# A change to a kernel

A Trainium2 kernel in Tile. Each change is traced through the code before it is run; then its result is given, and at the end why.

## The inputs

The reference program's inputs, by name, type and shape:

~~~text
L0_attn_x: float32 [4, 512, 256]
L0_attn_Wq_down: float32 [256, 48]
L0_attn_q_norm_w: float32 [48]
L0_attn_Wq_up: float32 [48, 2048]
L0_attn_Wq_rope: float32 [256, 1024]
L0_attn_Wkv_down: float32 [256, 64]
L0_attn_kv_norm_w: float32 [64]
L0_attn_Wk_up: float32 [64, 2048]
L0_attn_Wv_up: float32 [64, 2048]
L0_attn_Wk_rope: float32 [256, 1024]
L0_attn_Wout: float32 [2048, 256]
L0_ffn_gate_w: float32 [16, 256]
L0_ffn_W1: float32 [16, 176, 256]
L0_ffn_W2: float32 [16, 256, 176]
L0_ffn_W3: float32 [16, 176, 256]
L0_ffn_Ws1: float32 [352, 256]
L0_ffn_Ws2: float32 [256, 352]
L0_ffn_Ws3: float32 [352, 256]
L0_c: float32 [4, 256]
L0_wmod: float32 [256, 1536]
~~~

## The kernel

This version passes the check below. Parts that the changes do not touch are left out, as marked.

~~~python
from collections import deque
from contextlib import ExitStack
import numpy as np
import concourse.bass as bass
import concourse.tile as tile
from concourse import mybir
from concourse.bass import ts
from concourse.masks import make_identity
from concourse._compat import with_exitstack
F32 = mybir.dt.float32
I32 = mybir.dt.int32
AF = mybir.ActivationFunctionType
ALU = mybir.AluOpType
AX = mybir.AxisListType
PSUM = bass.MemoryType.PSUM
DRAM = bass.MemoryType.DRAM
P = 128
B, S, D = 4, 512, 256
NT = S // P
KD = D // P
H, HD, RD = 16, 128, 64
NPAIR = H // 2
DQ, DKV = 48, 64
E, I = 16, 176
NG, TOPG, TOPK = 4, 2, 4
SH = 2 * I
NB = B * NT
T = B * S
I2 = I // 2
NFS = (SH + P - 1) // P
LASTS = SH - (NFS - 1) * P
LAG = 2
CAP = T + P
XS = E * CAP + P
NTILE = (T * TOPK + E * (P - 1)) // P
EARLY = -((E * (P - 1) - (T - S) * TOPK) // P)
ROW = D + 2
NOWHERE = 1 << 20
BIG = 2.0**60
TINY = 2.0**-120
LN_EPS = 1e-5
RMS_EPS = 1e-6
ROUTE_STEPS = 2
AHEAD = 3
MW = (3, 7)
THETA = 10000.0
SCALE = (HD + RD) ** -0.5
SWAP = [i ^ 1 for i in range(32)]
@with_exitstack
def adaln_block(ctx: ExitStack, tc: tile.TileContext, a: dict):
    nc = tc.nc
    const = ctx.enter_context(tc.tile_pool(name="const", bufs=1))
    ident = const.tile([P, P], F32, name="ident")
    make_identity(nc, ident)
    x = const.tile([P, B * NT, D], F32, name="x")
    gw = const.tile([P, KD, E], F32, name="gw")
    before = const.tile([P, E, E], F32, name="before")
    tie = const.tile([P, E, E], F32, name="tie")
    tri = const.tile([P, P], F32, name="tri")
    ones = const.tile([P, P], F32, name="ones")
    kth = const.tile([P, TOPK, E], F32, name="kth")
    first = const.tile([P, E], F32, name="first")
    number = const.tile([P, 1], F32, name="number")
    dest = const.tile([P, NB, TOPK, 2], I32, name="dest")
    modT = const.tile([P, 4, B], F32, name="modT")
    run = const.tile([P, E], F32, name="run")
    half = const.tile([P, 2 * NT], F32, name="half")
    nc.vector.memset(half, -0.5)
    dram = ctx.enter_context(tc.tile_pool(name="dram", bufs=1, space=DRAM))
    xs = dram.tile([XS, ROW], F32, name="xs")
    ys = dram.tile([T * TOPK, D], F32, name="ys")
    modd = dram.tile([B, 4, D], F32, name="modd")
    h2d = dram.tile([B, P, KD, S], F32, name="h2d")
    tabs = [dram.tile([n, 2], I32, name=f"tab{i}") for i, n in enumerate((EARLY, NTILE - EARLY))]
    used = dram.tile([1, E], I32, name="used")
    rdd = dram.tile([B * NPAIR, 2 * NT, P], F32, name="rdd")
    fill = const.tile([P, ROW], F32, name="fill")
    taken = const.tile([P, E], F32, name="taken")
    psum = ctx.enter_context(tc.tile_pool(name="psum", bufs=2, space=PSUM))
    one = ctx.enter_context(tc.tile_pool(name="one", bufs=1))
    mw0 = ctx.enter_context(tc.tile_pool(name="mw0", bufs=MW[0]))
    x_dram = a["x"].rearrange("b (t p) d -> p (b t) d", p=P)
    out_dram = a["out"].rearrange("b (t p) d -> p (b t) d", p=P)
    def rsqrt(out, var, n):
        nc.gpsimd.tensor_tensor(out, var, half[:, 0:n], ALU.pow)
    def norm(pool, b, name, tag, out):
        st = pool.tile([P, NT, 6], F32, tag="st", name=f"st_{name}")
        mv = pool.tile([P, NT, 2], F32, tag="mv", name=f"mv_{name}")
        for t in range(NT):
            nc.vector.bn_stats(st[:, t, :], x[:, b * NT + t, :])
            nc.vector.bn_aggr(mv[:, t, :], st[:, t, :])
            yield
        ve = pool.tile([P, NT], F32, tag="ve", name=f"ve_{name}")
        nc.vector.tensor_scalar(ve, mv[:, :, 1], LN_EPS, None, ALU.add)
        rs = pool.tile([P, NT], F32, tag="rs", name=f"rs_{name}")
        rsqrt(rs, ve, NT)
        nb = pool.tile([P, NT], F32, tag="nb", name=f"nb_{name}")
        xn = pool.tile([P, NT, D], F32, tag=tag, name=f"xn_{name}")
        out.append(xn)
        yield LAG
        nc.vector.scalar_tensor_tensor(nb, mv[:, :, 0], -1.0, rs, ALU.mult, ALU.mult)
# ... lines 102 to 110 left out
    def spread(b):
        rows[b] = one.tile([P, 3, D], F32, tag="rows", name=f"rows_{b}")
        nc.sync.dma_start(rows[b], modd[b : b + 1, 0:3, :].to_broadcast([P, 3, D]))
    def rank(name, s, n, out):
        r = one.tile([P, NT, n], F32, tag="rk", name=f"rk_{name}")
        out.append(r)
        step = min(NT, 2 * E * E // n**2)
        for t in range(0, NT, step):
            shape = [P, step, n, n]
            sj = s[:, t : t + step].unsqueeze(2).to_broadcast(shape)
            si = s[:, t : t + step].unsqueeze(3).to_broadcast(shape)
            gr = one.tile(shape, F32, tag="gr", name=f"gr_{name}_{t}")
            nc.vector.tensor_tensor(gr, sj, si, ALU.subtract)
            if n > NG:
                yield
            nc.vector.tensor_tensor(
                gr, gr, tie[:, 0:n, 0:n].unsqueeze(1).to_broadcast(shape), ALU.is_gt
            )
            if n > NG:
                yield
            nc.vector.tensor_reduce(r[:, t : t + step], gr, AX.X, ALU.add)
            yield
    def scatter(row, to, b):
        def go():
            i = nc.gpsimd.indirect_dma_start(
                out=xs[:, :], out_offset=bass.IndirectOffsetOnAxis(ap=to, axis=0),
                in_=row, in_offset=None, bounds_check=XS - 1, oob_is_err=False,
            )
            tc.declare_no_dep(i.ins, group="scatter", reason="each row is written once")
            tc.add_to_no_dep_group("scatter", i.ins)
            tc.declare_no_dep(i.ins, group="pad", reason="those rows are no token's")
            if b == B - 1:
                tc.add_to_no_dep_group("late", i.ins)
        return go
    def route(b):
        xn = []
        yield from norm(one, b, f"f{b}", "xn", xn)
        xn = xn[0]
        h2T = one.tile([P, KD, S], F32, tag="h2T", name=f"h2T_{b}")
        engine = nc.gpsimd if b < B - 1 else nc.vector
        for t in range(NT):
            engine.tensor_tensor(xn[:, t, :], xn[:, t, :], rows[b][:, 2, :], ALU.mult)
            engine.tensor_tensor(xn[:, t, :], xn[:, t, :], rows[b][:, 1, :], ALU.add)
            yield LAG if t == NT - 1 else 0
        for k in range(KD):
            pt = psum.tile([P, S], F32, tag="st", bufs=4, name=f"pf_{b}_{k}")
            for t in range(NT):
                nc.tensor.transpose(pt[:, ts(t, P)], xn[:, t, ts(k, P)], ident)
            yield
            nc.scalar.copy(h2T[:, k, :], pt)
            yield LAG * k
        nc.scalar.dma_start(h2d[b], h2T)
        pg = psum.tile([P, NT, E], F32, tag="st", bufs=4, name=f"pgate_{b}")
        for t in range(NT):
            for k in range(KD):
                nc.tensor.matmul(
                    pg[:, t, :], h2T[:, k, ts(t, P)], gw[:, k, :],
                    start=(k == 0), stop=(k == KD - 1),
                )
        yield
        s = one.tile([P, NT, E], F32, tag="s", name=f"s_{b}")
        if b < B - 1:
# ... lines 173 to 175 left out
            nc.vector.reciprocal(s, s)
        else:
            nc.scalar.activation(s, pg, AF.Sigmoid)
            yield
            nc.vector.tensor_scalar(s, s, BIG, None, ALU.mult)
        gs = one.tile([P, NT, NG], F32, tag="gs", name=f"gs_{b}")
        nc.vector.tensor_reduce(gs, s.rearrange("p t (g e) -> p t g e", g=NG), AX.X, ALU.max)
        gm = []
        yield from rank(f"g{b}", gs, NG, gm)
        gm = gm[0]
        nc.vector.tensor_scalar(gm, gm, float(TOPG), None, ALU.is_lt)
        ms = one.tile([P, NT, E], F32, tag="ms", name=f"ms_{b}")
# ... lines 188 to 192 left out
        r = []
        yield from rank(f"e{b}", ms, E, r)
        r = r[0]
        sel = one.tile([P, NT, E], F32, tag="sel", name=f"sel_{b}")
        nc.vector.tensor_scalar(sel, r, float(TOPK), None, ALU.is_lt)
        yield LAG
        pp = psum.tile([P, NT, E], F32, tag="st", bufs=4, name=f"ppos_{b}")
        nc.tensor.matmul(pp, tri, sel, start=True, stop=False)
        nc.tensor.matmul(
            pp, ones, run.unsqueeze(1).to_broadcast([P, NT, E]), start=False, stop=False
        )
        for t in range(NT - 1):
            nc.tensor.matmul(
                pp[:, t + 1 :, :], ones, sel[:, t, :].unsqueeze(1).to_broadcast([P, NT - 1 - t, E]),
                start=False, stop=(t == NT - 2),
            )
        yield
        sums = one.tile([P, E], F32, tag="sums", name=f"sums_{b}")
        nc.vector.tensor_reduce(sums, sel.rearrange("p t e -> p e t"), AX.X, ALU.add)
        nc.vector.tensor_tensor(run, run, sums, ALU.add)
        if b == B - 1:
            yield from schedule(1)
        yield
        sv = one.tile([P, NT, 2, E], F32, tag="sv", name=f"sv_{b}")
# ... lines 217 to 220 left out
        tot = one.tile([P, NT], F32, tag="tot", name=f"tot_{b}")
        nc.vector.tensor_reduce(tot, sel, AX.X, ALU.add)
        rt = one.tile([P, NT], F32, tag="rt", name=f"rt_{b}")
# ... lines 224 to 227 left out
        yield
        shape = [P, NT, TOPK, E]
        eq = one.tile(shape, F32, tag="eq", name=f"eqk_{b}")
        nc.vector.tensor_tensor(
            eq, r.unsqueeze(2).to_broadcast(shape), kth.unsqueeze(1).to_broadcast(shape),
            ALU.is_equal,
        )
        yield
        sw = one.tile([P, NT, TOPK], F32, tag="sw", name=f"sw_{b}")
        to = dest[:, b * NT : (b + 1) * NT]
        for i in range(2):
            m = one.tile(shape, F32, tag="gr", name=f"mk_{b}_{i}")
            nc.vector.tensor_tensor(
                m, eq, sv[:, :, i, :].unsqueeze(2).to_broadcast(shape), ALU.mult
            )
            nc.vector.tensor_reduce(
# ... lines 244 to 246 left out
        si = one.tile([P, NT, TOPK], I32, tag="si", name=f"si_{b}", bufs=2)
# ... lines 248 to 250 left out
        for t, k2 in [(t, k2) for t in range(NT) for k2 in range(0, TOPK, 2)] + [(None, None)]:
# ... lines 252 to 256 left out
            if b < B - 1:
                tag = ("hr", "eq", "hr", "gr")[2 * (t % 2) + k2 // 2]
                h = one.tile([P, 2, ROW], F32, tag=tag, name=f"hr_{b}_{t}_{k2}", bufs=2 if tag == "hr" else 1)
            else:
                h = late_rows[t][:, k2 : k2 + 2, :]
            nc.scalar.copy(h[:, :, 0:D], xn[:, t, :].unsqueeze(1).to_broadcast([P, 2, D]))
            nc.vector.tensor_copy(h[:, :, D:].bitcast(I32), to[:, t, k2 : k2 + 2, :])
            filled.append([scatter(h[:, k, :], si[:, t, k2 + k : k2 + k + 1], b) for k in range(2)])
            yield "scatter"
        if b == B - 2:
            yield from schedule(0)
    def schedule(late):
        n_tiles = NTILE - EARLY if late else EARLY
        pn = psum.tile([P, E], F32, tag="st", bufs=4, name=f"pn_{late}")
        nc.tensor.matmul(pn, ones, run, start=True, stop=True)
        yield
        def small(name, w, dt=F32):
            return one.tile([P, w], dt, tag=f"sch_{name}", name=f"{name}_{late}")
        v = nc.vector
        ni = small("ni", E, I32)
        if late:
            ui = small("ui", E, I32)
            v.tensor_tensor(ui, pn, first, ALU.add)
        v.tensor_scalar(ni, pn, float(P - 1) if late else 0.0, None, ALU.add)
        v.tensor_scalar(ni, ni, 7, None, ALU.arith_shift_right)
        n = small("n", E)
# ... lines 283 to 285 left out
        m = one.tile([P, E, E], F32, tag="m", name=f"m_{late}")
# ... lines 287 to 321 left out
    def pad(g):
        _, v = nc.values_load_multi_w_load_instructions(
            used[:, ts(g, NT)], engines=[mybir.EngineType.SP], min_val=0, max_val=E * CAP,
            skip_runtime_bounds_check_because="at most T tokens choose an expert",
        )
        for i, r in enumerate(v):
            to = xs[bass.ds(r, P), :]
            to = bass.AP(to.tensor, to.offset, to.ap, dep_tracking_offset=(NT * g + i) * CAP * ROW)
            d = nc.sync.dma_start(to, fill)
            tc.declare_no_dep(d.ins, group="scatter", reason="these rows are no token's")
            tc.declare_no_dep(d.ins, group="early", reason="early tiles hold tokens alone")
            tc.add_to_no_dep_group("pad", d.ins)
            tc.add_to_no_dep_group("late", d.ins)
# ... lines 335 to 338 left out
    with ExitStack() as actx:
        aw = actx.enter_context(tc.tile_pool(name="aw", bufs=1))
        big = actx.enter_context(tc.tile_pool(name="big", bufs=2))
        tmp = actx.enter_context(tc.tile_pool(name="tmp", bufs=2))
        wdown = aw.tile([P, KD, DKV + DQ], F32, name="wdown")
        wqr = aw.tile([P, KD, H * RD], F32, name="wqr")
        wkr = aw.tile([P, KD, H * RD], F32, name="wkr")
        rope = aw.tile([P, 2, S], F32, name="rope")
        wqk = aw.tile([P, NPAIR, P], F32, name="wqk")
        cq = aw.tile([P, NT, P], F32, name="cq")
        wvo = aw.tile([P, NPAIR, D], F32, name="wvo")
        qn = aw.tile([DQ, 1], F32, name="qn")
        kvn = aw.tile([P, 1], F32, name="kvn")
        cT = aw.tile([P, KD, B], F32, name="cT")
        sc = aw.tile([P, KD, B], F32, name="sc")
        kb = [aw.tile([P, 2, S], F32, name=f"kb{i}") for i in range(2)]
        ckT = aw.tile([P, S], F32, name="ckT")
        wm = a["wmod"].rearrange("(k p) n -> p k n", p=P)
        room = tmp.tile([P, 4, KD, 2 * D], F32, tag="et", name="room", bufs=1)
        wmod = [room[:, i] for i in range(3)]
        wk = room[:, 3].rearrange("p k n -> p (k n)").rearrange("p (h r) -> p h r", r=DKV)
        wq = one.tile([P, H, DQ], F32, tag="h2T", name="wq")
        wv = [one.tile([P, H // 2, DKV], F32, tag="hr", name=f"wv{i}", bufs=2) for i in range(2)]
        wo = tmp.tile([P, H, D], F32, tag="a", name="wo")
# ... lines 363 to 380 left out
        def rest():
            for i in range(2):
                nc.sync.dma_start(wmod[1 + i], wm[:, :, (2 + 2 * i) * D : (4 + 2 * i) * D])
            for b in range(1, B):
                nc.sync.dma_start(x[:, ts(b, NT), :], x_dram[:, ts(b, NT), :])
            nc.sync.dma_start(gw, a["gw"].rearrange("(k p) n -> p k n", p=P))
            for t, n in ((before, "before"), (tie, "tie"), (tri, "tri"), (ones, "ones"), (kth, "kth"), (first, "first"), (number, "number"), (dest, "dest")):
                nc.sync.dma_start(t, a[n])
        def modulate():
            nc.scalar.activation(sc, cT, AF.Silu)
            pm = psum.tile([P, 4, B], F32, tag="st", bufs=4, name="pm")
            for m in range(4):
                for k in range(KD):
                    nc.tensor.matmul(
                        pm[:, m, :], wmod[0][:, k, ts(m, P)], sc[:, k, :],
                        start=(k == 0), stop=(k == KD - 1),
                    )
            nc.vector.tensor_copy(modT, pm)
            nc.vector.tensor_scalar(modT[:, 2:4, :], modT[:, 2:4, :], 1.0, None, ALU.add)
        def absorb():
            for g in range(2):
                pq = psum.tile([DQ, NPAIR, DKV], F32, tag="st", bufs=4, name=f"pwqk_{g}")
                for i in range(NPAIR):
                    nc.tensor.matmul(
                        pq[:, i, :], wq[:, g * NPAIR + i, :], wk[:, g * NPAIR + i, :],
                        start=True, stop=True,
                    )
                nc.vector.tensor_scalar(
                    wqk[0:DQ, ts(g, NPAIR // 2), :].rearrange("p j (i r) -> p (j i) r", i=2),
                    pq, qn, SCALE, ALU.mult, ALU.mult,
                )
        def gates():
            for g in range(NPAIR // 2):
                pv = psum.tile([P, 2, D], F32, tag="st", bufs=4, name=f"pwvo_{g}")
                for i in range(2):
                    for s in range(2):
                        h = 4 * g + 2 * i + s
                        nc.tensor.matmul(
                            pv[s * 64 : (s + 1) * 64, i, :], wv[h // NPAIR][:, h % NPAIR, :], wo[:, h, :], start=True, stop=True,
                        )
                yield
                nc.vector.tensor_scalar(wvo[:, ts(g, 2), :], pv, kvn, None, ALU.mult)
            mod = one.tile([B, 4, D], F32, tag="h2T", name="mod")
            for i in range(2):
                pg = psum.tile([B, 2, D], F32, tag="st", bufs=4, name=f"pg_{i}")
                for k in range(KD):
                    nc.tensor.matmul(
                        pg.rearrange("b i d -> b (i d)"), sc[:, k, :], wmod[1 + i][:, k, :],
                        start=(k == 0), stop=(k == KD - 1),
# ... lines 430 to 433 left out
            for i in (0, 3):
                yield
                g = mod[:, i]
                sign = tmp.tile([B, D], F32, tag="sign", name=f"sign_{i}", bufs=1)
# ... lines 438 to 443 left out
            nc.sync.dma_start(xs[E * CAP : XS, :], fill)
        st = {}
        def down(b):
            hT = big.tile([P, KD, S], F32, tag="hT", name=f"hT_{b}")
            d = st[b] = dict(hT=hT, qb={}, ctxT={})
            xn = []
            yield from norm(one, b, f"a{b}", "h2T" if b else "xn", xn)
            xn = xn[0]
            yield LAG
            for k in range(KD):
                pt = psum.tile([P, S], F32, tag="st", bufs=4, name=f"pt_{b}_{k}")
                for t in range(NT):
                    nc.tensor.transpose(pt[:, ts(t, P)], xn[:, t, ts(k, P)], ident)
                yield
                nc.scalar.activation(
# ... lines 459 to 461 left out
            pd = psum.tile([P, NT, DKV + DQ], F32, tag="st", bufs=4, name=f"pd_{b}")
            for t in range(NT):
                for k in range(KD):
                    nc.tensor.matmul(
                        pd[:, t, :], hT[:, k, ts(t, P)], wdown[:, k, :],
                        start=(k == 0), stop=(k == KD - 1),
                    )
            yield
            cr = one.tile([P, NT, DKV + DQ], F32, tag="cr", name=f"cr_{b}")
            nc.scalar.copy(cr, pd)
            yield
            sq = one.tile([P, NT, DKV + DQ], F32, tag="eq", name=f"sq_{b}")
            nc.vector.tensor_tensor(sq, cr, cr, ALU.mult)
            yield
            ss = one.tile([P, 2, NT], F32, tag="ss", name=f"ss_{b}")
# ... lines 477 to 481 left out
            rr = one.tile([P, 2, NT], F32, tag="rr", name=f"rr_{b}")
            rsqrt(rr.rearrange("p c t -> p (c t)"), ss.rearrange("p c t -> p (c t)"), 2 * NT)
            yield LAG
            ckv = d["ckv"] = big.tile([P, NT, 2, DKV], F32, tag="ckv", name=f"ckv_{b}")
# ... lines 486 to 495 left out
            pk = psum.tile([P, S], F32, tag="st", bufs=4, name=f"pk_{b}")
            for t in range(NT):
                nc.tensor.transpose(pk[:, ts(t, P)], ckv[:, t].rearrange("p i r -> p (i r)"), ident)
            yield
            nc.scalar.activation(ckT, pk, AF.Copy, scale=kvn)
            pc = psum.tile([P, S], F32, tag="st", bufs=4, name=f"pc_{b}")
            for t in range(NT):
                nc.tensor.transpose(pc[:, ts(t, P)], cq[:, t, :], ident)
            yield
            cqT = d["cqT"] = big.tile([P, S], F32, tag="cqT", name=f"cqT_{b}")
            nc.scalar.copy(cqT, pc)
        def keys(i):
            for s in range(2):
                r = slice(s * 64, s * 64 + 64)
                nc.gpsimd.tensor_copy(kb[i][r, s, :], ckT[r, :])
        def turned(b, j, which):
            d = st[b]
            if which == "q":
                d["qb"][j] = big.tile([P, 2, S], F32, tag="qb", name=f"qb_{b}_{j}")
            w, dst = (wqr, d["qb"][j]) if which == "q" else (wkr, kb[j % 2])
            pp = psum.tile([P, S], F32, tag="proj", name=f"pp{which}_{b}_{j}")
            for k in range(KD):
                nc.tensor.matmul(
                    pp, w[:, k, ts(j, P)], d["hT"][:, k, :], start=(k == 0), stop=(k == KD - 1)
                )
            t0 = tmp.tile([P, S], F32, tag="t0", name=f"t0{which}_{b}_{j}", bufs=1)
            nc.scalar.copy(t0, pp)
            def after():
                t1 = tmp.tile([P, S], F32, tag="t1", name=f"t1{which}_{b}_{j}", bufs=1)
                nc.gpsimd.tensor_tensor(t1, t0, rope[:, 0, :], ALU.mult)
                t2 = tmp.tile([P, S], F32, tag="t2", name=f"t2{which}_{b}_{j}", bufs=1)
                nc.vector.tensor_tensor(t2, pp, rope[:, 1, :], ALU.mult)
                t3 = tmp.tile([P, S], F32, tag="t3", name=f"t3{which}_{b}_{j}")
                nc.vector.stream_shuffle(t3, t2, SWAP)
                nc.gpsimd.tensor_tensor(dst[64:128, 0, :], t1[64:128, :], t3[64:128, :], ALU.add)
                nc.gpsimd.tensor_tensor(dst[0:64, 1, :], t1[0:64, :], t3[0:64, :], ALU.add)
            return after
        def absorbed(b, j):
            d = st[b]
            qb = d["qb"][j]
            pa = psum.tile([P, S], F32, tag="proj", name=f"pa_{b}_{j}")
            nc.tensor.matmul(pa, wqk[:, j, :], d["cqT"], start=True, stop=True)
            nc.scalar.copy(qb[0:64, 0, :], pa[0:64, :])
            nc.scalar.copy(qb[64:128, 1, :], pa[64:128, :])
        def score(b, j, slot):
            s, t = divmod(slot, NT)
            pc = psum.tile([P, S], F32, tag="st", bufs=4, name=f"psc_{b}_{j}_{slot}")
            nc.tensor.matmul(
                pc, st[b]["qb"][j][:, s, ts(t, P)], kb[j % 2][:, s, :], start=True, stop=True
            )
            return pc
        def soft(g, slot, pc):
            nm = tmp.tile([P, 1], F32, tag="nm", name=f"nm_{g}_{slot}", bufs=4)
            nc.vector.tensor_reduce(nm, pc, AX.X, ALU.max, negate=True)
            if slot == 0:
                den[g] = tmp.tile([P, 2 * NT], F32, tag="den", name=f"den_{g}", bufs=2)
                at[g] = tmp.tile([P, NT, 2, NT, NT, 32], F32, tag="a", name=f"a_{g}")
            if g < LASTP:
                e = tmp.tile([P, S], F32, tag="e", name=f"e_{g}_{slot}", bufs=4)
            else:
                e = at[g].rearrange("p l s h t j -> p (l s h t j)")[:, ts(slot, S)]
            nc.scalar.activation(e, pc, AF.Exp, bias=nm, accum_out=den[g][:, slot : slot + 1])
            es[g, slot] = e
            def after():
                s, t = divmod(slot, NT)
                if g == LASTP:
                    rd = tmp.tile([P, 1], F32, tag="rd1", name=f"rd_{g}_{slot}", bufs=4)
# ... lines 563 to 572 left out
        def move(g):
            rd = tmp.tile([P, 2 * NT], F32, tag="rd", name=f"rd_{g}", bufs=2)
            nc.vector.reciprocal(rd, den[g])
            rds[g] = rd
            et[g] = tmp.tile([P, NT, 2, NT, P], F32, tag="et", name=f"et_{g}", bufs=1)
            for q in range(NT):
                for l in range(NT):
                    nc.sync.dma_start(
                        et[g][ts(l, 32), q].rearrange("p s h n -> p (s h n)"),
                        at[g][ts(q, 32), l].rearrange("p s h t j -> p (s h t j)"),
                    )
        def everywhere(g):
            pr = psum.tile([2 * NT, P], F32, tag="st", bufs=4, name=f"prd_{g}")
            nc.tensor.transpose(pr, rds[g], ident)
            rdT = tmp.tile([2 * NT, P], F32, tag="rdT", name=f"rdT_{g}", bufs=1)
            rdb[g] = tmp.tile([P, S], F32, tag="rdb", name=f"rdb_{g}", bufs=1)
            def after():
                nc.scalar.copy(rdT, pr)
                nc.sync.dma_start(rdd[g], rdT)
                for s in range(2):
                    nc.sync.dma_start(
                        rdb[g][ts(s, 64), :],
                        rdd[g, ts(s, NT), :].rearrange("t p -> (t p)").unsqueeze(0).to_broadcast([64, S]),
                    )
            return after
        def flip(g, s, k, vector):
            pt = psum.tile([P, S], F32, tag="st", bufs=4, name=f"ptr_{g}_{s}_{k}")
            for t in range(NT):
                nc.tensor.transpose(pt[:, ts(t, P)], es[g, s * NT + t][:, ts(k, P)], ident)
            if (s, k) == (0, 0):
                et[g] = tmp.tile([P, NT, 2, NT, P], F32, tag="et", name=f"et_{g}", bufs=1)
            out = et[g][:, :, s, k, :].rearrange("p q (t j) -> p q t j", j=32)
            pt = pt.rearrange("p (t q j) -> p q t j", q=NT, j=32)
            if vector:
                nc.vector.tensor_copy(out, pt)
            else:
                nc.scalar.copy(out, pt)
        def values(g):
            b, j = pairs[g]
            d = st[b]
            cx = psum.tile([P, S], F32, tag="proj", name=f"cx_{g}")
            for k in range(NT):
                for s in range(2):
                    nc.tensor.matmul(
                        cx[s * 64 : s * 64 + 64, :].rearrange("p (q n) -> p q n", q=NT),
                        d["ckv"][:, k, 0, :], et[g][:, :, s, k, :],
                        start=(k == 0), stop=(k == NT - 1),
                    )
            def after():
                ctxT = d["ctxT"][j] = big.tile([P, S], F32, tag="ctxT", name=f"ctxT_{g}")
                out = ctxT.rearrange("p (t q j) -> p q t j", q=NT, j=32)
                v = cx.rearrange("p (q t j) -> p q t j", q=NT, j=32)
                if g == LASTP:
                    nc.vector.tensor_copy(out, v)
                else:
                    nc.vector.tensor_tensor(
                        out, v, rdb[g].rearrange("p (t q j) -> p q t j", q=NT, j=32), ALU.mult
                    )
            return after
        def project(g, t):
            b, j = pairs[g]
            d = st[b]
            if (j, t) == (0, 0):
                d["po"] = [
                    psum.tile([P, 2, D], F32, tag=f"po{t2}", bufs=1, name=f"po_{b}_{t2}")
                    for t2 in range(NT // 2)
                ]
                for po in d["po"]:
                    nc.tensor.matmul(
                        po.rearrange("p t d -> p (t d)"), wqk[64:65, 0, :],
                        wqk[64:65, 0:NT, :].rearrange("p j r -> p (j r)"), start=True, stop=False,
                    )
            t2 = t // 2
            nc.tensor.matmul(
                d["po"][t2][:, t % 2, :], d["ctxT"][j][:, ts(t, P)], wvo[:, j, :],
                start=False, stop=(j == NPAIR - 1 and t % 2 == 1),
            )
            if j == NPAIR - 1 and t % 2:
                o = one.tile([P, 2, D], F32, tag=("gr", "eq")[t2], name=f"o_{b}_{t2}")
                nc.vector.tensor_tensor(
                    o, d["po"][t2], rows[b][:, 0, :].unsqueeze(1).to_broadcast([P, 2, D]), ALU.mult
                )
                xb = x[:, b * NT + 2 * t2 : b * NT + 2 * t2 + 2, :]
                nc.gpsimd.tensor_tensor(xb, xb, o, ALU.add)
        steps = {"down": deque(), "route": deque()}
        ready = {"down": (0, None), "route": (0, None)}
        def step(kind, now, free=True, early=0):
            q = steps[kind]
            while q:
                at, held = ready[kind]
                if now + early < at or held and not free:
                    return False
                try:
                    n = next(q[0])
                    ready[kind] = (now + 1 + n, None) if isinstance(n, int) else (now + 1, n)
                    return True
                except StopIteration:
                    ready[kind] = now, None
                    q.popleft()
            return False
        def step_all(kind):
            while steps[kind]:
                step(kind, 1 << 20)
                ready[kind] = 0, None
        first_down = down(0)
        for _ in range(10):
            next(first_down)
        modulate()
        nc.gpsimd.tensor_scalar(wqr, wqr, SCALE, None, ALU.mult)
        for _ in range(4):
            next(first_down)
        turned_q = turned(0, 0, "q")
        for _ in range(3):
            next(first_down)
        turned_q()
        absorb()
        turned_k = turned(0, 0, "k")
        for _ in first_down:
# ... lines 691 to 694 left out
        rest()
        steps["route"].append(gates())
        pairs = [(b, j) for b in range(B) for j in range(NPAIR)]
        LASTP = len(pairs) - 1
        den, at, es, et, rds, rdb = {}, {}, {}, {}, {}, {}
        then_do = []
        ahead = None
        for g, (b, j) in enumerate(pairs):
            then = pairs[g + 1] if g < LASTP else None
            for slot in range(2 * NT):
                if (j, slot) == (2 if b == 0 else 0, 0) and b + 1 < B:
                    steps["down"].append(down(b + 1))
                if (j, slot) == (2, 0) and b:
                    steps["route"].append(route(b - 1))
                if (j, slot) == (6, 0):
                    spread(b)
                todo, then_do = then_do, []
                pc = ahead or score(b, j, slot)
                ahead = None
                turn = soft(g, slot, pc)
                for f in todo:
                    f()
                then_do.append(turn)
                if slot == 0 and g > 1:
                    ahead = score(b, j, 1)
                    then_do.append(values(g - 2))
                if slot == 1:
                    if j == 0:
                        keys(1)
                    if j == NPAIR - 1 and then:
                        keys(0)
                if then is not None:
# ... lines 727 to 730 left out
                    if slot == 3:
                        absorbed(*then)
                if slot == 2 and g:
                    then_do.append(everywhere(g - 1))
                if slot >= NT and g > 1:
                    project(g - 2, slot - NT)
                now = 2 * NT * g + slot
                step("down", now)
                step("route", now, slot in (0, 6, 7) or b == B - 1 and slot in (1, 5))
                if slot in (5, 7) or b == 0 and slot % 2 or b == B - 1:
                    step("route", now, False, early=1)
            if j == NPAIR - 2:
                step_all("down")
        for f in then_do:
            f()
        values(LASTP - 1)()
        step_all("route")
        for k in range(NT):
            for s in range(2):
# ... lines 750 to 754 left out
    mw = ctx.enter_context(tc.tile_pool(name="mw", bufs=MW[1]))
    mt = ctx.enter_context(tc.tile_pool(name="mt", bufs=2))
    found = {}
    def look_up(i):
        late = int(i >= EARLY)
        at = i - EARLY * late
        n = min(AHEAD, (NTILE - EARLY if late else EARLY) - at)
        _, v = nc.values_load_multi_w_load_instructions(
            tabs[late][at : at + n, :].rearrange("i c -> (i c)").unsqueeze(0),
# ... lines 764 to 771 left out
    def load(i):
        late = int(i >= EARLY)
        if i not in found:
            look_up(i)
        e, r = found.pop(i)
        pool = mw0 if i % sum(MW) < MW[0] else mw
        we = pool.tile([P, KD * 2 * I], F32, tag="we", name=f"we_{i}")
        nc.sync.dma_start(we, a["we"][bass.ds(e, 1)].rearrange("o p n -> p (o n)"))
        wl = pool.tile([I2, 2 * D], F32, tag="wl", name=f"wl_{i}")
        nc.sync.dma_start(wl, a["wl"][bass.ds(e, 1)].rearrange("o p n -> p (o n)"))
        xt = pool.tile([P, ROW], F32, tag="xt", name=f"xt_{i}")
        d = nc.sync.dma_start(xt, xs[bass.ds(r, P), :])
        if not late:
            tc.declare_no_dep(d.ins, group="late", reason="the last batch's rows come behind these")
            tc.add_to_no_dep_group("early", d.ins)
        return xt, we, wl
    def turn(xt, i):
        px = psum.tile([P, KD, P], F32, tag="st", bufs=4, name=f"px_{i}")
        for k in range(KD):
            nc.tensor.transpose(px[:, k, :], xt[:, ts(k, P)], ident)
        xT = mt.tile([P, KD, P], F32, tag="xT", name=f"xT_{i}", bufs=3)
        nc.vector.tensor_copy(xT, px)
        return xT
    def hidden(i, xT, we):
        ph = psum.tile([P, 2 * I], F32, tag="proj", name=f"ph_{i}")
        for k in range(KD):
            nc.tensor.matmul(
                ph, xT[:, k, :], we[:, k * 2 * I : (k + 1) * 2 * I],
                start=(k == 0), stop=(k == KD - 1),
            )
        g = mt.tile([P, I], F32, tag="g", name=f"g_{i}")
        nc.scalar.activation(g, ph[:, 0:I], AF.Silu)
        nc.vector.tensor_tensor(g, g, ph[:, I:], ALU.mult)
        return g
    def back(i, g):
        pg = psum.tile([I2, 2, P], F32, tag="st", bufs=4, name=f"pgT_{i}")
        for f in range(2):
            nc.tensor.transpose(pg[:, f, :], g[:, ts(f, I2)], ident)
        gT = mt.tile([I2, 2, P], F32, tag="gT", name=f"gT_{i}")
        nc.scalar.copy(gT, pg)
        return gT
    def output(i, gT, xt, we, wl):
        py = psum.tile([P, D], F32, tag=f"po{i % 2}", bufs=1, name=f"py_{i}")
        for f in range(2):
            nc.tensor.matmul(py, gT[:, f, :], wl[:, ts(f, D)], start=(f == 0), stop=(f == 1))
        y = mt.tile([P, D], F32, tag="y", name=f"y_{i}", bufs=12)
        nc.scalar.activation(y, py, AF.Copy, scale=xt[:, D : D + 1])
        s = nc.gpsimd.indirect_dma_start(
            out=ys[:, :],
            out_offset=bass.IndirectOffsetOnAxis(ap=xt[:, D + 1 : D + 2].bitcast(I32), axis=0),
            in_=y, in_offset=None, bounds_check=T * TOPK - 1, oob_is_err=False,
        )
        tc.declare_no_dep(s.ins, group="out", reason="each row is written once")
        tc.add_to_no_dep_group("out", s.ins)
    loaded, turned, g = {}, {}, {}
    ws13 = mt.tile([P, KD, 2 * SH], F32, name="ws13", bufs=1)
    ws2 = mt.tile([P, NFS, D], F32, name="ws2", bufs=1)
    gb = mt.tile([P, B, D], F32, name="gb", bufs=1)
    h2T = []
    late_rows = [mt.tile([P, TOPK, ROW], F32, tag=f"h{t}", name=f"hl_{t}", bufs=1) for t in range(NT)]
    last = route(B - 1)
    for i in range(-2, NTILE):
        if i + 2 < NTILE:
            loaded[i + 2] = load(i + 2)
            turned[i + 2] = turn(loaded[i + 2][0], i + 2)
        if i >= 0:
            gT = back(i, g.pop(i))
        if 0 <= i + 1 < NTILE:
# ... lines 840 to 842 left out
        if i >= 0:
            for _ in range(ROUTE_STEPS):
                if next(last, None):
                    break
        if EARLY - 8 <= i < EARLY - 8 + E // NT:
            pad(i - EARLY + 8)
        if i == EARLY + sum(MW):
            nc.sync.dma_start(ws13, a["ws13"].rearrange("(k p) n -> p k n", p=P))
            nc.sync.dma_start(
                ws2[:, 0 : NFS - 1, :], a["ws2"][0 : (NFS - 1) * P, :].rearrange("(f p) d -> p f d", p=P)
            )
            nc.sync.dma_start(ws2[0:LASTS, NFS - 1, :], a["ws2"][(NFS - 1) * P : SH, :])
            nc.sync.dma_start(gb, modd[:, 3, :].unsqueeze(0).to_broadcast([P, B, D]))
            for b in range(B):
                h2T.append(mt.tile([P, KD, S], F32, tag=f"h{b}", name=f"h2_{b}", bufs=1))
                nc.sync.dma_start(h2T[b], h2d[b])
    order.close()
    def combine(t):
        yt = mt.tile([P, TOPK, D], F32, tag="yt", name=f"yt_{t}", bufs=4)
        nc.sync.dma_start(
            yt, ys[t * P * TOPK : (t + 1) * P * TOPK, :].rearrange("(p k) d -> p k d", k=TOPK)
        )
        nc.vector.tensor_tensor(yt[:, 0:2, :], yt[:, 0:2, :], yt[:, 2:4, :], ALU.add)
        nc.gpsimd.tensor_tensor(yt[:, 0, :], yt[:, 0, :], yt[:, 1, :], ALU.add)
        nc.vector.tensor_tensor(yt[:, 0, :], yt[:, 0, :], gb[:, t // NT, :], ALU.mult)
        nc.gpsimd.tensor_tensor(x[:, t, :], x[:, t, :], yt[:, 0, :], ALU.add)
    def shared(b):
        gs = []
        for f in range(NFS):
            m = P if f < NFS - 1 else LASTS
            p = [psum.tile([P, S], F32, tag=("st", "proj")[i], bufs=(4, 2)[i], name=f"ps{i}_{b}_{f}") for i in range(2)]
            for i in range(2):
                for k in range(KD):
                    nc.tensor.matmul(
                        p[i][0:m, :], ws13[:, k, i * SH + f * P : i * SH + f * P + m], h2T[b][:, k, :],
                        start=(k == 0), stop=(k == KD - 1),
                    )
            g = mt.tile([P, S], F32, tag="sg", name=f"sg_{b}_{f}", bufs=6)
            nc.scalar.activation(g[0:m, :], p[0][0:m, :], AF.Silu)
            nc.vector.tensor_tensor(g[0:m, :], g[0:m, :], p[1][0:m, :], ALU.mult)
            gs.append(g)
        for t in range(NT):
            pz = psum.tile([P, D], F32, tag="st", bufs=4, name=f"pz_{b}_{t}")
            for f in range(NFS):
                m = P if f < NFS - 1 else LASTS
                nc.tensor.matmul(
                    pz, gs[f][0:m, ts(t, P)], ws2[0:m, f, :], start=(f == 0), stop=(f == NFS - 1)
                )
            z = mt.tile([P, D], F32, tag="z", name=f"z_{b}_{t}", bufs=4)
            nc.vector.tensor_tensor(z, pz, gb[:, b, :], ALU.mult)
            nc.vector.tensor_tensor(z, z, x[:, b * NT + t, :], ALU.add)
            nc.sync.dma_start(out_dram[:, b * NT + t, :], z)
    for b in range(B):
        for t in range(NT):
            combine(b * NT + t)
        shared(b)
def _rope_tables():
    f32 = np.float32
    freqs = f32(1.0) / f32(THETA) ** (np.arange(0, RD, 2, dtype=f32) / f32(RD))
    ang = np.outer(np.arange(S, dtype=f32), freqs.astype(f32)).astype(f32).astype(np.float64)
    cos = np.repeat(np.cos(ang).T, 2, axis=0)
    sin = np.repeat(np.sin(ang).T, 2, axis=0)
    sin[1::2] *= -1.0
    both = np.stack([np.tile(cos, (2, 1)), np.tile(sin, (2, 1))], axis=1)
    return np.ascontiguousarray(both.astype(f32))
def kernel(**inputs):
    import concourse.bacc as bacc
    from concourse.bass_utils import run_bass_kernel_spmd
    v = {k: np.asarray(t) for k, t in inputs.items()}
    def swap_pairs(w):
        return w.reshape(D, NPAIR, 2, RD)[:, :, ::-1].reshape(D, H * RD)
# ... lines 914 to 916 left out
    fill[:, D + 1] = np.full(P, NOWHERE, np.int32).view(np.float32)
    token = np.arange(T, dtype=np.int32).reshape(NB, P).T
    arrays = {
        "x": v["L0_attn_x"],
# ... lines 921 to 924 left out
        "kvn": np.tile(v["L0_attn_kv_norm_w"], 2).reshape(P, 1),
# ... lines 926 to 931 left out
        "gw": v["L0_ffn_gate_w"].T,
        "ws13": np.concatenate([v["L0_ffn_Ws1"], v["L0_ffn_Ws3"]]).T,
        "ws2": v["L0_ffn_Ws2"].T,
        "we": np.concatenate([w13[:, :P], w13[:, P:]], axis=2),
        "wl": np.concatenate([w2[:, :I2], w2[:, I2:]], axis=2),
# ... lines 937 to 940 left out
        "ones": np.ones((P, P), np.float32),
        "kth": np.broadcast_to(np.arange(TOPK, dtype=np.float32)[:, None], (P, TOPK, E)),
        "first": np.broadcast_to(np.arange(E, dtype=np.float32) * CAP, (P, E)),
        "number": np.arange(P, dtype=np.float32).reshape(P, 1),
        "dest": np.stack([np.zeros((P, NB, TOPK), np.int32), token[:, :, None] * TOPK + np.arange(TOPK, dtype=np.int32)], axis=3),
        "fill": fill,
    }
    arrays = {k: np.ascontiguousarray(t) for k, t in arrays.items()}
    nc = bacc.Bacc("TRN2", target_bir_lowering=False, num_devices=1)
    aps = {
        k: nc.dram_tensor(f"in_{k}", t.shape, mybir.dt.from_np(t.dtype), kind="ExternalInput").ap()
        for k, t in arrays.items()
    }
    aps["out"] = nc.dram_tensor("out_x", (B, S, D), F32, kind="ExternalOutput").ap()
# ... lines 955 to 959 left out
~~~

## The check

Each version is built for the chip and then run in the instruction-level simulator with its race detector on. The run must end, and the outputs must be finite and agree with the reference within bounds. A version can fail by a data race, a semaphore race, a deadlock, NaN or inf, wrong values, a read of memory that it has not written, or a refusal by the build. The simulator fills memory that was never written with NaN and refuses most reads of bytes that still belong to an earlier tile. Tile gives a tile its slot at its first write; tiles of one tag take their slots in the order in which the code first writes them, while other ready work may be reordered; a deadlock over slots is found when the kernel is built.

## Change 1, to the kernel above

~~~diff
--- before.py
+++ after.py
@@ -1,5 +1,6 @@
 from collections import deque
 from contextlib import ExitStack
+from itertools import chain
 import numpy as np
 import concourse.bass as bass
 import concourse.tile as tile
@@ -42,6 +43,7 @@
 RMS_EPS = 1e-6
 ROUTE_STEPS = 2
 AHEAD = 3
+BESIDE = (8, 19)
 MW = (3, 7)
 THETA = 10000.0
 SCALE = (HD + RD) ** -0.5
@@ -648,7 +650,7 @@
                 start=False, stop=(j == NPAIR - 1 and t % 2 == 1),
             )
             if j == NPAIR - 1 and t % 2:
-                o = one.tile([P, 2, D], F32, tag=("gr", "eq")[t2], name=f"o_{b}_{t2}")
+                o = tmp.tile([P, 2, D], F32, tag="e", name=f"o_{b}_{t2}", bufs=4)
                 nc.vector.tensor_tensor(
                     o, d["po"][t2], rows[b][:, 0, :].unsqueeze(1).to_broadcast([P, 2, D]), ALU.mult
                 )
@@ -736,7 +738,7 @@
                     project(g - 2, slot - NT)
                 now = 2 * NT * g + slot
                 step("down", now)
-                step("route", now, slot in (0, 6, 7) or b == B - 1 and slot in (1, 5))
+                step("route", now, slot in (0, 6) or b == B - 1 and slot in (5, 7))
                 if slot in (5, 7) or b == 0 and slot % 2 or b == B - 1:
                     step("route", now, False, early=1)
             if j == NPAIR - 2:
@@ -823,6 +825,48 @@
         )
         tc.declare_no_dep(s.ins, group="out", reason="each row is written once")
         tc.add_to_no_dep_group("out", s.ins)
+    def combine(t):
+        yt = mt.tile([P, TOPK, D], F32, tag="yt", name=f"yt_{t}", bufs=4)
+        nc.sync.dma_start(
+            yt, ys[t * P * TOPK : (t + 1) * P * TOPK, :].rearrange("(p k) d -> p k d", k=TOPK)
+        )
+        engine = nc.vector if t % 2 else nc.gpsimd
+        engine.tensor_tensor(yt[:, 0:2, :], yt[:, 0:2, :], yt[:, 2:4, :], ALU.add)
+        nc.gpsimd.tensor_tensor(yt[:, 0, :], yt[:, 0, :], yt[:, 1, :], ALU.add)
+        nc.vector.tensor_tensor(yt[:, 0, :], yt[:, 0, :], gb[:, t // NT, :], ALU.mult)
+        nc.vector.tensor_tensor(x[:, t, :], x[:, t, :], yt[:, 0, :], ALU.add)
+        nc.sync.dma_start(out_dram[:, t, :], x[:, t, :])
+    def load_h2(b):
+        tag, n = ("yt", 4) if b < 2 else (f"h{b}", 1)
+        h2T.append(mt.tile([P, KD, S], F32, tag=tag, name=f"h2_{b}", bufs=n))
+        nc.sync.dma_start(h2T[b], h2d[b])
+    def shared(b):
+        gs = []
+        for f in range(NFS):
+            m = P if f < NFS - 1 else LASTS
+            p = [psum.tile([P, S], F32, tag=("st", "proj")[i], bufs=(4, 2)[i], name=f"ps{i}_{b}_{f}") for i in range(2)]
+            for i in range(2):
+                for k in range(KD):
+                    nc.tensor.matmul(
+                        p[i][0:m, :], ws13[:, k, i * SH + f * P : i * SH + f * P + m], h2T[b][:, k, :],
+                        start=(k == 0), stop=(k == KD - 1),
+                    )
+            g = mt.tile([P, S], F32, tag="sg", name=f"sg_{b}_{f}", bufs=6)
+            nc.scalar.activation(g[0:m, :], p[0][0:m, :], AF.Silu)
+            nc.vector.tensor_tensor(g[0:m, :], g[0:m, :], p[1][0:m, :], ALU.mult)
+            gs.append(g)
+            yield
+        for t in range(NT):
+            pz = psum.tile([P, D], F32, tag="st", bufs=4, name=f"pz_{b}_{t}")
+            for f in range(NFS):
+                m = P if f < NFS - 1 else LASTS
+                nc.tensor.matmul(
+                    pz, gs[f][0:m, ts(t, P)], ws2[0:m, f, :], start=(f == 0), stop=(f == NFS - 1)
+                )
+            z = mt.tile([P, D], F32, tag="z", name=f"z_{b}_{t}", bufs=4)
+            nc.vector.tensor_tensor(z, pz, gb[:, b, :], ALU.mult)
+            nc.vector.tensor_tensor(x[:, b * NT + t, :], x[:, b * NT + t, :], z, ALU.add)
+            yield
     loaded, turned, g = {}, {}, {}
     ws13 = mt.tile([P, KD, 2 * SH], F32, name="ws13", bufs=1)
     ws2 = mt.tile([P, NFS, D], F32, name="ws2", bufs=1)
@@ -830,6 +874,7 @@
     h2T = []
     late_rows = [mt.tile([P, TOPK, ROW], F32, tag=f"h{t}", name=f"hl_{t}", bufs=1) for t in range(NT)]
     last = route(B - 1)
+    beside = chain(shared(0), shared(1))
     for i in range(-2, NTILE):
         if i + 2 < NTILE:
             loaded[i + 2] = load(i + 2)
@@ -846,56 +891,29 @@
                     break
         if EARLY - 8 <= i < EARLY - 8 + E // NT:
             pad(i - EARLY + 8)
-        if i == EARLY + sum(MW):
+        if i >= BESIDE[1]:
+            next(beside, None)
+        if i == BESIDE[0]:
             nc.sync.dma_start(ws13, a["ws13"].rearrange("(k p) n -> p k n", p=P))
             nc.sync.dma_start(
                 ws2[:, 0 : NFS - 1, :], a["ws2"][0 : (NFS - 1) * P, :].rearrange("(f p) d -> p f d", p=P)
             )
             nc.sync.dma_start(ws2[0:LASTS, NFS - 1, :], a["ws2"][(NFS - 1) * P : SH, :])
             nc.sync.dma_start(gb, modd[:, 3, :].unsqueeze(0).to_broadcast([P, B, D]))
-            for b in range(B):
-                h2T.append(mt.tile([P, KD, S], F32, tag=f"h{b}", name=f"h2_{b}", bufs=1))
-                nc.sync.dma_start(h2T[b], h2d[b])
+            load_h2(0)
+            load_h2(1)
+        if i == EARLY + sum(MW):
+            load_h2(2)
+            load_h2(3)
+    first_sums = 2
+    t = 0
+    for n, _ in enumerate(chain(shared(2), shared(3))):
+        if n >= first_sums:
+            combine(t)
+            t += 1
+    for t in range(t, NB):
+        combine(t)
     order.close()
-    def combine(t):
-        yt = mt.tile([P, TOPK, D], F32, tag="yt", name=f"yt_{t}", bufs=4)
-        nc.sync.dma_start(
-            yt, ys[t * P * TOPK : (t + 1) * P * TOPK, :].rearrange("(p k) d -> p k d", k=TOPK)
-        )
-        nc.vector.tensor_tensor(yt[:, 0:2, :], yt[:, 0:2, :], yt[:, 2:4, :], ALU.add)
-        nc.gpsimd.tensor_tensor(yt[:, 0, :], yt[:, 0, :], yt[:, 1, :], ALU.add)
-        nc.vector.tensor_tensor(yt[:, 0, :], yt[:, 0, :], gb[:, t // NT, :], ALU.mult)
-        nc.gpsimd.tensor_tensor(x[:, t, :], x[:, t, :], yt[:, 0, :], ALU.add)
-    def shared(b):
-        gs = []
-        for f in range(NFS):
-            m = P if f < NFS - 1 else LASTS
-            p = [psum.tile([P, S], F32, tag=("st", "proj")[i], bufs=(4, 2)[i], name=f"ps{i}_{b}_{f}") for i in range(2)]
-            for i in range(2):
-                for k in range(KD):
-                    nc.tensor.matmul(
-                        p[i][0:m, :], ws13[:, k, i * SH + f * P : i * SH + f * P + m], h2T[b][:, k, :],
-                        start=(k == 0), stop=(k == KD - 1),
-                    )
-            g = mt.tile([P, S], F32, tag="sg", name=f"sg_{b}_{f}", bufs=6)
-            nc.scalar.activation(g[0:m, :], p[0][0:m, :], AF.Silu)
-            nc.vector.tensor_tensor(g[0:m, :], g[0:m, :], p[1][0:m, :], ALU.mult)
-            gs.append(g)
-        for t in range(NT):
-            pz = psum.tile([P, D], F32, tag="st", bufs=4, name=f"pz_{b}_{t}")
-            for f in range(NFS):
-                m = P if f < NFS - 1 else LASTS
-                nc.tensor.matmul(
-                    pz, gs[f][0:m, ts(t, P)], ws2[0:m, f, :], start=(f == 0), stop=(f == NFS - 1)
-                )
-            z = mt.tile([P, D], F32, tag="z", name=f"z_{b}_{t}", bufs=4)
-            nc.vector.tensor_tensor(z, pz, gb[:, b, :], ALU.mult)
-            nc.vector.tensor_tensor(z, z, x[:, b * NT + t, :], ALU.add)
-            nc.sync.dma_start(out_dram[:, b * NT + t, :], z)
-    for b in range(B):
-        for t in range(NT):
-            combine(b * NT + t)
-        shared(b)
 def _rope_tables():
     f32 = np.float32
     freqs = f32(1.0) / f32(THETA) ** (np.arange(0, RD, 2, dtype=f32) / f32(RD))
~~~

### Trace

1. Hunks in order.
   - Import of `chain` and `BESIDE = (8, 19)`: names only.
   - `o` in `project` moves from `one` tags `gr`/`eq` to `tmp` tag `e`, bufs 4.
   - The `free` argument of `step("route", ...)` changes from slots 0, 6, 7 (plus 1, 5 for the last b) to 0, 6 (plus 5, 7).
   - `combine` and `shared` move before the expert loop, and `load_h2` is new there. `shared` becomes a generator and adds `z` into `x`; `combine` adds into `x` and writes `out`. h2_0 and h2_1 take tag `yt`.
   - The loop runs `beside` from i = 19, and loads ws13, ws2, gb, h2_0, h2_1 at i = 8 and h2_2, h2_3 at i = 43.
   - The tail interleaves shared(2) and shared(3) with combines, and `order.close()` now comes after them.

2. Constants. NT=4, KD=2, NFS=3, LASTS=96, NB=16. NTILE=(8192+2032)//128=79. EARLY=-((2032-6144)//128)=33. `EARLY + sum(MW)` = 43, so all trigger values of i (8, 19, 43) lie inside range(-2, 79).

3. `o`: [P,2,D] fp32 is 2048 bytes per partition, and `e` is [P,S], also 2048, with bufs 4 both times; the slot does not grow. Can the shared tag make a cycle? `project(g - 2, slot - NT)` allocates `o` at slots 5 and 7 of pair (b+1, 1), after `soft` has made e for that slot. Up to that point `todo` has run the earlier slot's `after`. The body of `after` is partly left out. `o` is written by one vector op and read by the Pool add `nc.gpsimd.tensor_tensor(xb, xb, o, ALU.add)`, both on the next lines. That add needs only po, rows and x, all produced earlier in code, so no later e is needed to free an `o`. For LASTP, e lives inside `at[g]`, and `flip` reads four of them without holding `e` slots.

4. Operands of `o`: vector reads `d["po"][t2]` in PSUM and rows in SBUF, one PSUM input only; the Pool add touches SBUF alone. Legal: the Trainium skill's PSUM page bars GpSimd from PSUM and a second PSUM input on VectorE, and neither occurs here.

5. `free` in `step`: `if now + early < at or held and not free`. `held` is a non-int yield; a bare `yield` gives None, so only `yield "scatter"` is affected. Does `gates` slow down, so that `spread(0)` reads modd before its write? Gates' visible yields are bare, so its pace is unchanged.

6. Scatter pace. Each route has 8 scatter yields. For b<3 the rate drops from 3 to 2 per pair, and for b=3 from 5 to 4. Route(0) is appended at (1, j=2); roughly 40 slots of earlier yields and lags at about 10 steps per pair reach about j=6, and the scatters run into b=2, j about 2. Its trailing scatters now overlap (2, j=1), where `o` used to take `gr` and `eq`; moving `o` to `e` removes that mixing.

7. Remaining mixing: `sq_{b}` in `down` shares `eq` with `hr` tiles and `eqk`. If sq comes in code while an `hr` is held for a later `go()`, sq waits for that scatter. The scatter reads h, si and xs and depends on nothing from `down`, so the wait ends. In the other direction sq is consumed by the `ss` work directly after. No loop of waits appears.

8. `spread(b)` at (b, 6), tag `rows`, bufs 1: the old rows are read by route(b-1) in its `engine.tensor_tensor` steps and by `project` at (b, 1). With route(1) starting about (2, 3), its rows reads come within about 12 steps, before j=6. Were they later in code, rows_2 would have to wait for them. `step_all("route")` empties whatever remains, schedule(0) included, before the expert loop.

9. i = 8: `load_h2(0)` and `load_h2(1)` read h2d[0] and h2d[1], written by `nc.scalar.dma_start(h2d[b], h2T)` in routes 0 and 1, already issued. gb reads modd, written through gates. ws2's third part is filled on rows 0:96, and it is read as `ws2[0:m, f, :]` with m=96: no unwritten bytes.

10. Tag `yt`: h2 is 2·512·4=4096 bytes and yt is 4·256·4=4096. First-write order is h2_0, h2_1, yt_0, yt_1, yt_2 onwards. yt_2 needs h2_0 released. Shared has 3+4=7 yields, so `beside` gives 14: shared(0) on i=19..25, shared(1) on i=26..32; from i=33 `next(beside, None)` is empty. All readers of h2_0 and h2_1 are in code before any combine.

11. i = 43: h2_2 and h2_3 use tags `h2`, `h3`, shared with late_rows. Does the last route fill late_rows before that? The pace of `last` and the number 43 are unchanged, and tags h0 and h1 now have only late_rows. The hidden yields are not countable, but no printed line of this change delays `last`; h2d[3] likewise precedes i=43 as far as its own early step shows.

12. PSUM in the loop. shared takes one `st` and one `proj` per f step and consumes both in the same step (`activation`, then `tensor_tensor` on p[1]); pz is also consumed at once. A route step may hold up to two `st` tiles over a yield: ppos_3 and, in `schedule(1)`, pn_1. With 4 `st` slots, px, pgT and ps0 each turn over between. No holder's reader takes data from a later st tile, and four slots likely suffice. sg has 6 bufs and three live tiles per b; shared(2) reuses shared(0)'s finished tiles.

13. x ordering. `shared(0)` writes x tiles 0..3 from i=22, while route(3) reads x tiles 12..15 in `norm`: disjoint. Routes 0 to 2 have already read theirs. Does `combine(t)` send x out before z is added? Tail: n=0..6 is shared(2), with z for tiles 8..11 at n=3..6; n=7..13 is shared(3), with tiles 12..15 at n=10..13. combine(n-2) runs at n>=2: combine(0) at n=2, combine(8) at n=10, combine(11) at n=13. Tiles 12..15 are combined by `for t in range(t, NB)` with t=12. Every z add precedes its output, and 16 tiles go out once each.

14. combine operands: even t runs the first add on Pool over SBUF yt, legal. ys readers follow all `output` scatters in code; `declare_no_dep` group "out" covers scatters only, so the load keeps its dependency. The final DMA of `x[:, t, :]` follows the last add, tracked by Tile. The sum is the same up to rounding order.

15. Names: `g` in shared is local; `h2T` is a list bound before `beside` first runs; `h2T[1]` exists from i=8 and `h2T[3]` from i=43. `order` is defined in left-out lines; the moved code is itself in a valid dependency order, so a tighter ordering there has no visible cycle.

16. Weighing: no certain fault was found. The riskiest new access is h2_0/h2_1 in `yt` slots that combines reuse, closed by the 14 yields ending at i=32. Next is slower scatters mixing with `down` on tag `eq`, closed by the scatter's independence from `down`. A slot deadlock in unseen lines is the main residual risk. The forecast is a pass.

Verdict before the run: it passes the check (chance of passing: 80 in 100).

### Result

The version passed the check. It also gave the right result on a Trainium2 chip.

## Why change 1 passed

A near version deadlocked:

~~~text
DeadlockException: Deadlock detected!
Tile hl_0_5382 (needed by I-6306, InstTensorCopy from kernel.py::265) is waiting for a slot of tag 'h0' of pool 'mt' (bufs=1); all of that tag's slots are held by h2_0_5782.
Tile wl_31_6775 (needed by I-6776, InstDMACopy from kernel.py::783) is waiting for a slot of tag 'wl' of pool 'mw0' (bufs=3); all of that tag's slots are held by wl_21_6233, wl_22_6277, wl_30_6717.
If the tiles on a line above must be live at the same time, raise bufs= for their tag or give some of them another tag.
  line 971, in kernel: with tile.TileContext(nc) as tc:
~~~

From that version to this one:

~~~diff
--- before.py
+++ after.py
@@ -671,5 +671,5 @@
                 except StopIteration:
                     ready[kind] = now, None
-                    q.popleft(); print("END", kind, now/8)
+                    q.popleft()
             return False
         def step_all(kind):
@@ -831,5 +831,6 @@
             yt, ys[t * P * TOPK : (t + 1) * P * TOPK, :].rearrange("(p k) d -> p k d", k=TOPK)
         )
-        nc.gpsimd.tensor_tensor(yt[:, 0:2, :], yt[:, 0:2, :], yt[:, 2:4, :], ALU.add)
+        engine = nc.vector if t % 2 else nc.gpsimd
+        engine.tensor_tensor(yt[:, 0:2, :], yt[:, 0:2, :], yt[:, 2:4, :], ALU.add)
         nc.gpsimd.tensor_tensor(yt[:, 0, :], yt[:, 0, :], yt[:, 1, :], ALU.add)
         nc.vector.tensor_tensor(yt[:, 0, :], yt[:, 0, :], gb[:, t // NT, :], ALU.mult)
@@ -837,5 +838,6 @@
         nc.sync.dma_start(out_dram[:, t, :], x[:, t, :])
     def load_h2(b):
-        h2T.append(mt.tile([P, KD, S], F32, tag=f"h{b}", name=f"h2_{b}", bufs=1))
+        tag, n = ("yt", 4) if b < 2 else (f"h{b}", 1)
+        h2T.append(mt.tile([P, KD, S], F32, tag=tag, name=f"h2_{b}", bufs=n))
         nc.sync.dma_start(h2T[b], h2d[b])
     def shared(b):
~~~

The place that could break is tag `h0`, bufs 1, which early h2 tiles could share with `late_rows`. The near version used `tag=f"h{b}"` for every b, so at i = 8 `h2_0` took `h0`. `hl_0` is first written later, by the last route, and needs `h0`.

The message says this outright: `hl_0_5382`, needed by I-6306, waits for `h0`, held by `h2_0_5782`. I-6306 follows `wl_22_6277`, allocated in trip i = 20, and that trip's route step precedes its `next(beside, None)`. By these ids it likely lies in trip 20, before the f = 1 and f = 2 reads of `h2_0` (trips 20 and 21). Later work then likely stuck behind the copy. The exact links back to `h2_0`'s release are not named; `wl_31` waiting on `wl_21`, `wl_22` and `wl_30` looks like a consequence.

The deciding rule is Tile's: a slot goes to the first writer and is kept until its accessors finish. The line `tag, n = ("yt", 4) if b < 2 else (f"h{b}", 1)` leaves `h0` and `h1` to `late_rows`. `h2_2` and `h2_3` still share `h2` and `h3`, but load at i = 43, as all four did in the passing kernel. The `yt` slots of `h2_0` and `h2_1` are safe because `shared(0)` and `shared(1)` end at i = 32, before any `combine`.

The trace in hindsight. The forecast was right. Steps 10 and 11 decided it: 14 yields from i = 19 end at i = 32, and "tags h0 and h1 now have only late_rows" is the true protection. Step 11 did not say what an i = 8 load on `h0` would cause, and step 16 ranked the `yt` reuse above it.

No step's conclusion is false here. One clause of step 7 is: the scatter does not read `xs`; `out=xs[:, :]` shows that it writes it.

Steps 6, 9, 11 and 15 rested partly on left-out lines of `route`, `gates` and the definition of `order`. The pass settles the doubts in steps 7, 11 and 15 about slot cycles for this build; the chip's right result supports the step 13 ordering there too.

To carry over. When a prefetch into a bufs=1 tag moves earlier, find every other tile of that tag and check whether its first write now falls between the prefetch and the prefetched tile's last read.
